# A change to a kernel

A Trainium2 kernel in raw Bass. Each change is traced through the code before it is run; then its result is given, and at the end why.

## The inputs

From the reference program:

~~~python
kernel_name = 'mk_adj_resnorm_d2_adj_r2_7e97f9'
_drawn_inputs = setup_inputs
def setup_inputs(seed: int=0):
    np.random.seed(seed)
    _w = jnp.asarray
    def _rec_inputs():
        import jax
        import jax.numpy as jnp
        _gk = jax.random.key(seed)
        x = -0.000929 + 1 * jax.random.normal(jax.random.fold_in(_gk, 1), (8192, 64), jnp.float32)
        _w = (1.0 + jnp.arange(8192, dtype=jnp.float32)) ** (-0.5)
        _w = _w / _w.mean()
        _pij = jnp.clip(0.000244141 * _w[:, None] * _w[None, :], 0.0, 1.0)
        _a = jax.random.uniform(jax.random.fold_in(_gk, 2), (8192, 8192)) < _pij
        _af = _a.astype(jnp.float32)
        adj = _af
        return (x, adj)
    x, adj = _rec_inputs()
    def _L0_gnn_setup():
        import jax, jax.numpy as jnp
        import numpy as np
        N, D_IN, D_OUT = (8192, 64, 64)
        AVG_DEG = 32.0
        L2_EPS = 1e-12
        key = jax.random.key(seed)
        kx, ka, kw, kb = jax.random.split(key, 4)
        X = jax.random.normal(kx, (N, D_IN), dtype=jnp.float32)
        adj = (jax.random.uniform(ka, (N, N)) < AVG_DEG / N).astype(jnp.float32)
        bound = 1.0 / np.sqrt(2 * D_IN)
        W = jax.random.uniform(kw, (2 * D_IN, D_OUT), dtype=jnp.float32, minval=-bound, maxval=bound)
        b = jax.random.uniform(kb, (D_OUT,), dtype=jnp.float32, minval=-bound, maxval=bound)
        return {'X': X, 'adj': adj, 'W': W, 'b': b}
    _L0_gnn_all = _L0_gnn_setup()
    _L0_gnn_in = {k: v for k, v in _L0_gnn_all.items() if k in ('W', 'b')}
    del _L0_gnn_all
    def _L1_gnn_setup():
        import jax, jax.numpy as jnp
        import numpy as np
        HOP = 2
        N = 8192
        HIDDEN = 64
        key = jax.random.key(seed)
        k1, k2, k3 = jax.random.split(key, 3)
        user_embs = jax.random.normal(k1, (N, HIDDEN), dtype=jnp.float32)
        adj = jax.random.uniform(k2, (N, N), dtype=jnp.float32)
        limit = float(np.sqrt(6.0 / (2 * HIDDEN + HIDDEN)))
        W = jax.random.uniform(k3, (HOP, 2 * HIDDEN, HIDDEN), dtype=jnp.float32, minval=-limit, maxval=limit)
        return {'user_embs': user_embs, 'adj': adj, 'W': W}
    _L1_gnn_all = _L1_gnn_setup()
    _L1_gnn_in = {k: v for k, v in _L1_gnn_all.items() if k in ('W',)}
    del _L1_gnn_all
    return {'x': x, 'adj': adj, 'L0_gnn_W': _L0_gnn_in['W'], 'L0_gnn_b': _L0_gnn_in['b'], 'L1_gnn_W': _L1_gnn_in['W']}
def setup_inputs(seed=0):
    import zlib
    import numpy as np
    out = dict(_drawn_inputs(seed))
    spreads = {}
    factors = {}
    for name, (base, spread) in spreads.items():
        noise = np.random.default_rng([zlib.crc32(name.encode()), seed]).standard_normal(out[name].shape)
        drawn = base * np.exp(spread * noise) if base else spread * noise
        out[name] = jnp.asarray(drawn.astype(out[name].dtype))
    for name, factor in factors.items():
        out[name] = (out[name] * factor).astype(out[name].dtype)
    return out
~~~

## The kernel

This version passes the check below. Parts that the changes do not touch are left out, as marked.

~~~python
from contextlib import ExitStack
import concourse.bass as bass
from concourse import mybir
ALU = mybir.AluOpType
ACT = mybir.ActivationFunctionType
AX = mybir.AxisListType
F32 = mybir.dt.float32
BF16 = mybir.dt.bfloat16
F8 = mybir.dt.float8e4
F32R = mybir.dt.float32r
U8 = mybir.dt.uint8
U32 = mybir.dt.uint32
P = 128
N = 8192
D = 64
BLK = 1024
NB = N // BLK
TB = BLK // P
HALF = BLK // 2
QH = TB // 2
NW = BLK // 16
STEPS = 2 * NB
ALL = STEPS * NB
XHI, XMID, XLO, YLO, YHI, YMID, PARTS = 0, 64, 128, 192, 256, 320, 384
GROUPS = 3
# ... lines 26 to 29 left out
LAST_ROWS = [7, 0, 6, 1, 5, 2, 4, 3]
ROWS = list(range(NB - 1, -1, -1)) + LAST_ROWS
def halves(row, col, one, two):
    return [(row, col, h, one, two) for h in range(2)]
def unit_order():
    units = []
    for row, col, one, two in [(6, 6, 1, 0), (5, 5, 1, 0), (7, 7, 1, 0), (6, 7, 1, 0), (5, 6, 1, 0), (5, 7, 1, 0),
                               (6, 7, 0, 1), (5, 7, 0, 1), (4, 4, 1, 0), (5, 6, 0, 1)]:
        units += halves(row, col, one, two)
    for row in range(4, -1, -1):
        if row < 4:
            units += halves(row, row, 1, 0)
        for col in range(NB - 1, row, -1):
            units += halves(row, col, 1, 1)
    for row in LAST_ROWS:
        for col in list(range(1, row + 1)) + [0]:
            units += halves(row, col, 0, 1)
# ... lines 47 to 52 stand in the diff
    sums = []
    if one:
        sums.append(("one", row))
    if two:
        sums.append(("two" if col > row else "low", row))
    return sums
OPENED, CLOSED = {}, {}
for _u, _unit in enumerate(UNITS):
# ... lines 61 to 69 left out
def acc_of(sum):
    kind, row = sum
    return ACC_ONE[row] if kind == "one" else ACC_TWO if kind == "two" else LAST_ROWS.index(row) % 3
def saved_before(sum, h):
    least = 0
    for (other, half), count in SAVED.items():
        if half == h and acc_of(other) == acc_of(sum) and CLOSED[other, half] < OPENED[sum, h]:
            least = max(least, count)
    return least
def last_of(k):
    kind = "one" if k < NB else "low"
    return CLOSED[(kind, ROWS[k]), 1]
OWN_AFTER = [6, 9, 15] + [min(last_of(k) + 2, NU - 1) for k in range(3, 2 * NB)]
UPPER_AFTER = [None, 16, 21] + [last_of(k) + 2 for k in range(3, NB)]
TURN_AFTER = [3, 7, 11, 17] + [last_of(k) + 3 for k in range(3, 2 * NB - 1)]
# ... lines 85 to 95 left out
LN_EPS = 1e-5
L2_EPS = 1e-12
def gnn_kernel(nc, x, adj, w0, b0, w1, out):
    adj_t = adj.rearrange("(j q p) (i c) -> j i p q c", q=TB, p=P, c=BLK)
    out_t = out.rearrange("(j t p) d -> j p t d", t=TB, p=P)
    with ExitStack() as ctx:
        def sb(name, shape, dt):
            return ctx.enter_context(nc.sbuf_tensor(name, shape, dt))
        def psum(name, shape, dt):
            return ctx.enter_context(nc.psum_tensor(name, shape, dt))
        def sem(name):
            return ctx.enter_context(nc.semaphore(name))
        packed_at = -(-nc.sbuf_base // 32) * 32
        packed = sb("packed", [P, NB * NB * 2 * TB * NW], U8)
        def place():
            return -(-nc.sbuf_base // 32) * 32
        def over(name, at, shape):
            return nc.alloc_sbuf_tensor_at(name, shape, F32R, offset=at)
        wide_at = place()
        raw = sb("raw", [P, 4, 2 * BLK], F32)
        marks = sb("marks", [P, 2, QH, BLK], F8)
        planes = sb("planes", [P, 2, TB, HALF], F8)
        wide = over("wide", wide_at, [P, AHEAD, TB, HALF])
        feats, feats_at = [], []
        for g in range(GROUPS):
            feats_at.append(place())
            feats.append(sb(f"feats{g}", [P, N // P, P], BF16))
        row_bytes = TB * P * 4
        y_high = sb("y_high", [P, 4, TB, P], F32R)
# ... lines 125 to 129 left out
        def pair_of(high, mid, low, J):
            return high[:, J - 4] if J >= 4 else mid[:, J - 2] if J >= 2 else low[:, J]
        def y_pair(J):
            return pair_of(y_high, y_mid, y_low, J)
        def x2_pair(J):
            return pair_of(x2_high, x2_mid, x2_low, J)
        zpart = sb("zpart", [P, NB, TB * D], F32)
        agg = [sb(f"agg{g}", [P, BLK], F32) for g in range(GROUPS)]
        featT = sb("featT", [P, HALF], F32)
        src = sb("src", [P, TB * D], F32)
        z = sb("z", [P, TB * D], F32)
        twos = sb("twos", [P, 2, TB * 4, NW], U8)
        kept_y = twos[:, 0].rearrange("p a n -> p (a n)").bitcast(F32)
        sq = agg[0][:, 0:TB * D]
        rest = agg[1][:, 0:TB * D]
        nonzero = sb("nonzero", [P, NB * TB, NB], F32)
        result = nc.alloc_sbuf_tensor_at("result", [P, 2, TB * D], F32, offset=packed_at + 2 * TB * NW)
# ... lines 147 to 157 stand in the diff
        w_y_self = w_own[:, 4 * D:6 * D].rearrange("p (n c) -> p n c", n=2)
        w_x2_self = w_own[:, 6 * D:8 * D].rearrange("p (n c) -> p n c", n=2)
        w_a0 = sb("w_a0", [P, D], F32)
# ... lines 161 to 166 stand in the diff
        root = sb("root", [P, TB], F32)
        minus_half = sb("minus_half", [P, TB], F32)
        ones = sb("ones", [P, 1], F32)
        worth = sb("worth", [P, QH], F32)
        wrong = sb("wrong", [1, 1], F32)
        wrong_int = sb("wrong_int", [1, 1], mybir.dt.int32)
        general = packed[:, :].bitcast(F32)
# ... lines 174 to 177 left out
        ps_epi = psum("ps_epi", [P, HALF], F32)
        banks = [ps_epi, ps_pack]
        consts = sem("consts")
# ... lines 181 to 196 left out
        x2_ready = sem("x2_ready")
# ... lines 198 to 200 left out
        epi_filled = sem("epi_filled")
        epi_drained = sem("epi_drained")
        chain = sem("chain")
        half_chain = [sem(f"half_chain{n}") for n in range(2)]
        stat_ready = sem("stat_ready")
# ... lines 206 to 212 stand in the diff
        unit_done = sem("unit_done")
        sums_saved = sem("sums_saved")
        turned = sem("turned")
        turn_saved = sem("turn_saved")
        own_weighed = sem("own_weighed")
        own_read = sem("own_read")
        upper_weighed = sem("upper_weighed")
        upper_read = sem("upper_read")
        tanh_done = sem("tanh_done")
        masked_y = sem("masked_y")
        masked_x2 = sem("masked_x2")
        pair_step = sem("pair_step")
        y_pair_ready = sem("y_pair_ready")
        y7_step = sem("y7_step")
        y7_scaled = sem("y7_scaled")
        y_summed = sem("y_summed")
        summed = sem("summed")
# ... lines 230 to 249 left out
        def tiles(ap):
            return ap.rearrange("p (t d) -> p t d", d=D)
        def spread(ap):
            return ap.unsqueeze(2).to_broadcast([P, TB, D])
        def part(J, col):
            return feats[col // P][:, bass.ds(J * TB, TB), col % P:col % P + D]
        def bytes_of(J, I, h):
            width = TB * NW
            return packed[:, bass.ds(((J * NB + I) * 2 + h) * width, width)]
        def words_of(J, I, h):
            width = TB * NW
            ap = packed[:, bass.ds(((J * NB + I) * 2 + h) * width, width)].bitcast(U32)
            return ap.rearrange("p (a n) -> p a n", a=TB)
# ... lines 263 to 269 stand in the diff
        CHUNKS = N // BLK
        g_base = [3, 3 + GC[0] * NT, 3 + (GC[0] + GC[1]) * NT]
        def unless_binary(eng):
            eng.wait_ge(checked, CHECK)
            return eng.value_load(wrong_int[:, :], min_val=0, max_val=1 << 24)
        def load_x(eng, I):
            eng.dma_start(tiles(zpart[:, I, :]), x[I * BLK:(I + 1) * BLK, :].rearrange("(t p) d -> p t d", p=P)
# ... lines 277 to 279 left out
        def _(sp):
            weights = [
                (w_self[0:D, 0, 0:D], w0[0:D, :]), (w_self[0:D, 0, D:2 * D], w0[D:2 * D, :]),
                (w_self[D:P, 1, 0:D], w0[0:D, :]), (w_self[D:P, 1, D:2 * D], w0[D:2 * D, :]),
# ... lines 284 to 290 stand in the diff
            ]
            for J in range(NB):
                for k, I in enumerate(ORDERS[J]):
                    for u in range(4):
# ... lines 295 to 305 left out
            for m, J in enumerate(LAST_ROWS):
                sp.wait_ge(out_ready, m + 1)
                sp.dma_start(out_t[J], tiles(result[:, m % 2])).then_inc(out_stored[m % 2], 16)
# ... lines 309 to 328 left out
        def _(act):
            load_x(act, ORDERS[0][0])
            def count_step(J, s):
                k, h = divmod(s, 2)
                for u in (2 * h, 2 * h + 1):
                    act.wait_ge(marked, J * 4 * NB + (4 * k + u + 1))
                    for q in range(2):
                        words = raw[:, u, q * BLK:(q + 1) * BLK]
                        tile, I = J * TB + (2 * u + q), ORDERS[J][k]
                        ins = act.activation(words, words.bitcast(U32), ACT.Sign,
                                             accum_out=nonzero[:, tile:tile + 1, I])
                    ins.then_inc(counted, 1)
            def save_acc(J, h):
# ... lines 342 to 345 left out
                for g in range(GROUPS):
                    ins = act.activation(agg[g][:, h * HALF:(h + 1) * HALF], acc[g][:, h, :], ACT.Copy, scale=0.5)
                ins.then_inc(acc_saved, 1)
            def save_own(J):
                act.wait_ge(epi_filled, USES_1 * J + 1)
                act.activation(featT[:, :], ps_epi[:, :], ACT.Copy).then_inc(epi_drained, 1)
# ... lines 352 to 360 left out
            def low_bits(u):
                act.wait_ge(twos_ready, u + 1)
                if u >= AHEAD:
                    act.wait_ge(unit_done, u - AHEAD + 1)
                elif u == AHEAD - 1:
                    act.wait_ge(product_done, ALL)
# ... lines 367 to 373 stand in the diff
                    act.wait_ge(own_weighed, 2 * k)
                act.activation(featT[:, :], ps_epi[:, :], ACT.Copy).then_inc(turn_saved, 1)
            def save_sum(key):
                (kind, row), h = key
                act.wait_ge(unit_done, CLOSED[key] + 1)
                k = NB - 1 - row if kind != "low" else NB + LAST_ROWS.index(row)
                if kind == "one":
                    target = agg[1]
                    if k > 0:
                        act.wait_ge(own_weighed, 2 * k)
                elif kind == "two":
                    target = agg[0]
                    if k > 1:
                        act.wait_ge(upper_weighed, k - 1)
                else:
                    target = agg[k % 2]
# ... lines 390 to 393 left out
                act.activation(target[:, h * HALF:(h + 1) * HALF], acc[acc_of((kind, row))][:, h, :], ACT.Copy,
# ... lines 395 to 399 left out
            for u in range(NU + AHEAD + 8):
                if u < NU:
                    low_bits(u)
                for k in range(2 * NB):
                    if TURN_AFTER[k] + 3 == u:
# ... lines 405 to 416 left out
        def _(pool):
# ... lines 418 to 420 left out
            for q in range(QH):
                for half in range(2):
                    pool.wait_ge(bits_ready, 1 + 2 * q + half)
                    pool.affine_select(out=pow2[:, q, :], in_=pow2[:, q, :], compare_op=ALU.not_equal,
                                       fill=float(2 ** (2 * q + half)) / 2, base=-half * NW,
                                       pattern=[[-1, NW]], channel_multiplier=1).then_inc(bits_ready, 1)
# ... lines 427 to 431 left out
            def deviation(n, cols=slice(0, TB)):
                pool.wait_ge(stat_ready, n)
                pool.tensor_scalar(stat[:, cols], stat[:, cols], 1.0 / D, LN_EPS, ALU.mult, ALU.add).then_inc(pool_step, 1)
# ... lines 435 to 438 left out
                pool.tensor_tensor(root[:, cols], stat[:, cols], minus_half[:, cols], ALU.pow).then_inc(root_ready, 1)
            pool.memset(feats[YHI // P][:, :, :], 0.0).then_inc(consts, 1)
            pool.memset(minus_half[:, :], -0.5).then_inc(consts, 1)
            pool.memset(ident[:, :], 0.0).then_inc(consts, 1)
# ... lines 443 to 451 stand in the diff
            for half in range(2):
                normal(2 * NB - 1 + half, slice(TB // 2 * half, TB // 2 * (half + 1)))
            for half in range(2):
# ... lines 455 to 511 stand in the diff
                    pool.wait_ge(steps, value)
                    pool.tensor_tensor(root[:, 0:1], stat[:, 0:1], minus_half[:, 0:1], ALU.pow).then_inc(rooted, 1)
                with pool.Fori(0, NT) as J:
                    general_power(J * GC[0] + (g_base[0] + 12))
# ... lines 516 to 519 left out
        def _(pe):
            def pack(J, s):
# ... lines 522 to 527 left out
                for a in range(TB):
                    for q in range(QH):
                        mm = pe.matmul(ps_pack[:, a * NW:(a + 1) * NW], marks[:, h, q, a * P:(a + 1) * P],
                                       pow2[:, q, :], start=q == 0, stop=q == QH - 1)
                mm.then_inc(pack_done, 1)
            def multiply(I, h, groups, start, opens=()):
                pass_wait(pe)
                for a in range(TB):
                    for g in groups:
                        mm = pe.matmul(acc[g][:, h, :], feats[g][:, I * TB + a, :], planes[:, h, a, :],
                                       start=(start or g in opens) and a == 0, stop=a == TB - 1,
                                       skip_group_check=True)
                return mm
            def turn(J):
                pe.wait_ge(consts, CONSTS)
# ... lines 543 to 545 left out
                for pair in range(4):
                    mm = pe.transpose(ps_epi[:, pair * P:(pair + 1) * P], zpart[:, J, pair * P:(pair + 1) * P],
                                      ident[:, :])
                mm.then_inc(epi_filled, 1)
            def weigh(bank, first_tile, count, products, width):
                pe.wait_ge(weights_landed, WEIGHTS)
                pass_wait(pe)
                for t in range(count):
                    tile = first_tile + t
                    rows = slice(tile * P, (tile + 1) * P)
                    turned = featT[:, tile // 2 * P:(tile // 2 + 1) * P]
                    for n, (lhs, w, col) in enumerate(products):
                        at = t * width + col
                        sums, weights = (turned, w[:, tile % 2]) if lhs is None else (lhs[:, rows], w)
                        mm = pe.matmul(bank[:, at:at + weights.shape[1]], sums, weights, start=n == 0,
                                       stop=n == len(products) - 1, skip_group_check=True)
                mm.then_inc(epi_filled, 1)
            ONE = [(None, w_self, 0), (agg[2], w_y[:, :], 2 * D), (agg[0], w_a0[:, :], D), (agg[1], w_a1[:, :], D)]
            def weigh_tile(J, t):
                pe.wait_ge(acc_saved, 2 * J + 1 + t // 4)
                pe.wait_ge(epi_drained, USES_1 * J + 1 + t)
                weigh(ps_epi, t, 1, ONE, 3 * D)
            def block_one(J):
                order = ORDERS[J]
                opening = order.index(0)
                for s in range(STEPS):
                    k, h = divmod(s, 2)
                    I = order[k]
# ... lines 574 to 583 left out
                    if J == 0 and k == opening:
                        pe.wait_ge(consts, CONSTS)
# ... lines 586 to 597 left out
            for pair in range(4):
                pe.wait_ge(acc_saved, 2 * NB - 1 + pair // 2)
                if pair == 1:
                    pe.wait_ge(pack_saved, ALL)
                pe.wait_ge(epi_drained, EPI_END - 4 + max(0, pair - 1))
                weigh(banks[pair % 2], 2 * pair, 2, ONE, 3 * D)
            def check_sums():
# ... lines 605 to 607 left out
                pe.wait_ge(checked, 3)
                pe.matmul(ps_pack[0:1, 0:ALL], ones[:, :], packsum[:, :], start=True, stop=False)
                counts = nonzero[:, :, :].rearrange("p (j h q) i -> p q j i h", j=NB, h=2)
                for q in range(QH):
                    mm = pe.matmul(ps_pack[0:1, 0:ALL], worth[:, q:q + 1], counts[:, q], start=False,
# ... lines 613 to 634 stand in the diff
                else:
                    pe.wait_ge(own_read, k)
                for half in range(2):
                    pe.wait_ge(sums_saved, SAVED[(kind, ROWS[k]), half])
                    for t in range(4):
                        tile = 4 * half + t
                        at = ps_pack[:, tile * D:(tile + 1) * D]
                        pe.matmul(at, featT[:, tile // 2 * P:(tile // 2 + 1) * P], w_of[:, tile % 2], start=True,
                                  stop=False, skip_group_check=True)
                        mm = pe.matmul(at, sums[:, tile * P:(tile + 1) * P], w[:, :], start=False, stop=True,
                                       skip_group_check=True)
                    mm.then_inc(own_weighed, 1)
            def weigh_upper(k):
                turns = sum(1 for at in TURN_AFTER if at < UPPER_AFTER[k])
                pe.wait_ge(turn_saved, turns)
                if k > 1:
                    pe.wait_ge(upper_read, k - 1)
# ... lines 652 to 658 stand in the diff
                row, col, h, one, two = UNITS[u]
                pe.wait_ge(high_ready, u + 1)
                pe.wait_ge(low_ready, u + 1)
                for key in sums_of(UNITS[u]):
                    if key[0] == "one":
                        if col == 7:
                            pe.wait_ge(y7_step, 4)
                        else:
                            pe.wait_ge(y_pair_ready, 3 if col >= 4 else 7 - col)
                    else:
                        pe.wait_ge(x2_ready, NB - col)
# ... lines 670 to 676 left out
                    pair = y_pair(col) if key[0] == "one" else x2_pair(col)
                    for a in range(TB):
                        mm = pe.matmul(acc[acc_of(key)][:, h, :], pair[:, a, :], wide[:, u % AHEAD, a, :],
                                       start=begins and a == 0, stop=a == TB - 1, skip_group_check=True)
                mm.then_inc(unit_done, 1)
            for u in range(NU):
# ... lines 683 to 685 left out
                for k in range(2 * NB):
                    if OWN_AFTER[k] == u:
                        weigh_own(k)
                    if k < NB and UPPER_AFTER[k] == u:
                        weigh_upper(k)
                    if TURN_AFTER[k] == u:
                        turn_own(k)
            with pe.If(unless_binary(pe) > 0):
# ... lines 694 to 696 left out
                for L in range(3):
                    with pe.Fori(0, NT) as J:
                        m = J + L * NT
                        for c in range(CHUNKS):
# ... lines 701 to 706 left out
                            for a in range(TB):
                                mm = pe.transpose(acc[0][:, a // 4, (a % 4) * P:(a % 4 + 1) * P],
                                                  raw[:, c % 2, a * P:(a + 1) * P], ident[:, :])
                            mm.then_inc(turned_chunk, 1)
                            pe.wait_ge(saved_chunk, m * CHUNKS + (c + 2))
                            pass_wait(pe)
                            for a in range(TB):
                                mm = pe.matmul(ps_epi[:, 0:D + 1], agg[0][:, a * P:(a + 1) * P],
                                               features[L][:, c * TB + a, :], start=c + a == 0,
                                               stop=c == CHUNKS - 1 and a == TB - 1)
                            mm.then_inc(added_chunk, 1)
                        at = J * GC[L] + g_base[L]
                        pe.wait_ge(steps, at + 2)
                        pass_wait(pe)
                        pe.transpose(ps_pack[0:D, 0:P], z[:, 0:D], ident[:, :])
                        pe.transpose(ps_pack[0:D, P:2 * P], src[:, 0:D], ident[:, :]).then_inc(small_done, 1)
                        pe.wait_ge(steps, at + 3)
                        pass_wait(pe)
                        if L == 0:
                            pe.matmul(acc[1][:, 0, 0:2 * D], featT[0:D, P:2 * P], w_self[0:D, 0, :], start=True, stop=True)
                            pe.matmul(acc[1][:, 0, D:2 * D], featT[0:D, 0:P], w_a0[0:D, :], start=False, stop=True,
                                      skip_group_check=True).then_inc(small_done, 1)
                        else:
                            w, w_of = (w_y, w_y_self) if L == 1 else (w_x2, w_x2_self)
                            pe.matmul(acc[1][:, 0, 0:D], featT[0:D, P:2 * P], w_of[0:D, 0, :], start=True, stop=False)
# ... lines 732 to 734 left out
        def _(dve):
            def mark(J, s, pair):
                k, h = divmod(s, 2)
                u = 2 * h + pair
# ... lines 739 to 741 left out
                out_ap = marks[:, h, 2 * pair:2 * pair + 2, :].rearrange("p q c -> p (q c)")
                dve.tensor_scalar(out_ap.bitcast(U8), raw[:, u, :], 1.0, 64.0, ALU.is_equal,
                                  ALU.mult).then_inc(marked, 1)
            def save_pack(J, s, I):
                dve.wait_ge(pack_done, J * STEPS + (s + 1))
                dve.tensor_scalar(bytes_of(J, I, s % 2), ps_pack[:, :], 1.0, None, ALU.mult, ALU.add,
                                  accum_out=packsum[:, bass.ds((J * NB + I) * 2 + s % 2, 1)]).then_inc(pack_saved, 1)
            def expand(J, I, h, used, wide=None):
                if used is not None:
                    dve.wait_ge(product_done, used)
                    pass_wait(dve)
                words = words_of(J, I, h)
                wide = planes[:, h, :, :].bitcast(U32) if wide is None else wide
                for bit in range(8):
                    shift, op = (6 - bit, ALU.logical_shift_left) if bit < 7 else (1, ALU.logical_shift_right)
                    ins = dve.tensor_scalar(wide[:, :, bit * NW // 4:(bit + 1) * NW // 4], words, shift,
                                            0x40404040, op, ALU.bitwise_and)
                ins.then_inc(planes_ready, 1)
            def split_three(J, whole, col, low_col, n, done):
                hi, mid, low = (part(J, c) for c in (col, col + D, low_col))
                dve.tensor_copy(hi, tiles(whole)).then_inc(split, 1)
                dve.wait_ge(split, 3 * n + 1)
                dve.tensor_tensor(tiles(rest), tiles(whole), hi, ALU.subtract).then_inc(split, 1)
                dve.wait_ge(split, 3 * n + 2)
                dve.tensor_copy(mid, tiles(rest)).then_inc(split, 1)
                dve.wait_ge(split, 3 * n + 3)
                dve.tensor_tensor(low, tiles(rest), mid, ALU.subtract).then_inc(done, 1)
            def split_x(k):
                I = ORDERS[0][k]
                dve.wait_ge(xin_landed[I], 16)
                split_three(I, zpart[:, I, :], XHI, XLO, k, x_ready)
            def degrees(J):
                dve.wait_ge(counted, 4 * NB * (J + 1))
                dve.tensor_reduce(rdeg[:, :], nonzero[:, J * TB:(J + 1) * TB, :], AX.X, ALU.add).then_inc(degree_step, 1)
                dve.wait_ge(degree_step, 3 * J + 1)
                dve.tensor_scalar(rdeg[:, :], rdeg[:, :], 1.0, 1.0, ALU.add, ALU.max).then_inc(degree_step, 1)
# ... lines 778 to 780 left out
            def keep_own(J):
                dve.tensor_copy(src[:, :], zpart[:, J, :]).then_inc(src_kept, 1)
                dve.wait_ge(src_kept, J + 1)
            def drain(J, first, count, use, bank=ps_epi):
# ... lines 785 to 787 left out
                for n in range(count):
                    t = first + n
                    dve.scalar_tensor_tensor(z[:, t * D:(t + 1) * D], ps[:, n, D:2 * D], rdeg[:, t:t + 1],
                                             bias[:, :], ALU.mult, ALU.add).then_inc(biased, 1)
                dve.tensor_copy(tiles(zpart[:, J, cols]), ps[:, :, 2 * D:3 * D])
                dve.wait_ge(biased, J * TB + first + count)
                dve.tensor_tensor(tiles(z[:, cols]), tiles(z[:, cols]), ps[:, :, 0:D], ALU.add).then_inc(epi_drained, 1)
            def finish_one(J, n, half=None):
                first, count = (0, TB) if half is None else (half * TB // 2, TB // 2)
                t = slice(first, first + count)
                zt, sqt, xt = tiles(z[:, :])[:, t], tiles(sq)[:, t], tiles(src[:, :])[:, t]
                signal, base = (chain, C1 * J) if half is None else (half_chain[half], 0)
                def wide_of(ap):
                    return ap[:, t].unsqueeze(2).to_broadcast([P, count, D])
                if n == 1:
                    dve.wait_ge(epi_drained, USES_1 * (J + 1) if half is None else EPI_END - 2 + 2 * half)
                    dve.scalar_tensor_tensor(sqt, zt, 0.0, zt, ALU.max, ALU.mult).then_inc(signal, 1)
                elif n == 2:
                    dve.wait_ge(signal, base + 1)
                    dve.tensor_reduce(stat[:, t], sqt, AX.X, ALU.add).then_inc(stat_ready, 1)
                elif n == 3:
                    dve.wait_ge(root_ready, 2 * J + 1 + (half or 0))
                    dve.scalar_tensor_tensor(zt, zt, 0.0, wide_of(root[:, :]), ALU.max, ALU.mult).then_inc(signal, 1)
                elif n == 4:
                    dve.wait_ge(signal, base + 2)
                    dve.tensor_tensor(zt, zt, xt, ALU.add).then_inc(signal, 1)
                elif n == 5:
                    dve.wait_ge(signal, base + 3)
                    dve.tensor_reduce(mean[:, t], zt, AX.X, ALU.add).then_inc(signal, 1)
                elif n == 6:
                    dve.wait_ge(signal, base + 4)
                    dve.scalar_tensor_tensor(zt, wide_of(mean[:, :]), -1.0 / D, zt, ALU.mult, ALU.add).then_inc(signal, 1)
                elif n == 7:
                    dve.wait_ge(signal, base + 5)
                    dve.tensor_tensor(sqt, zt, zt, ALU.mult).then_inc(signal, 1)
                elif n == 8:
                    dve.wait_ge(signal, base + 6)
                    dve.tensor_reduce(stat[:, t], sqt, AX.X, ALU.add).then_inc(stat_ready, 1)
                else:
                    dve.wait_ge(root_ready, 2 * J + 2 if half is None else 2 * J + 3 + half)
                    dve.tensor_tensor(zt, zt, wide_of(root[:, :]), ALU.mult).then_inc(y7_scaled if half == 1 else y_ready, 1)
            def keep_y(J):
# ... lines 830 to 837 stand in the diff
                order = ORDERS[J]
                for s in range(STEPS):
                    n = J * STEPS + s
                    if n + 2 < ALL:
# ... lines 842 to 854 left out
                    if J > 0:
# ... lines 856 to 860 left out
                        if s == 12:
                            dve.wait_ge(y_ready, J)
                            split_three(J - 1, z[:, :], YHI, YLO, NB + J - 1, x1_ready)
                            if J > 4:
                                keep_y(J - 1)
            dve.memset(feats[YLO // P][:, :, YLO % P:YLO % P + D], 0.0).then_inc(lo_zeroed, 1)
            for pair in range(2):
                mark(0, 0, pair)
            split_x(0)
            save_pack(0, 0, 7)
            dve.wait_ge(pack_saved, 1)
            expand(0, 7, 0, None)
            for pair in range(2):
                mark(0, 1, pair)
# ... lines 875 to 886 stand in the diff
                elif u == 0:
                    dve.wait_ge(y_pair_ready, 3)
                words = words_of(row, col, h)
                room = twos[:, u % 2].rearrange("p (a g) n -> p a (g n)", a=TB).bitcast(U32)
                for g in range(4):
# ... lines 892 to 897 stand in the diff
                    dve.wait_ge(unit_done, u - AHEAD + 1)
                elif u == AHEAD - 1:
                    dve.wait_ge(product_done, ALL)
# ... lines 901 to 907 stand in the diff
                high_bits(u)
            degrees(NB - 1)
            keep_own(NB - 1)
            two_bits(0)
# ... lines 912 to 914 left out
            for pair in range(2):
                drain(NB - 1, 2 * pair, 2, EPI_END - 3 + pair, banks[pair])
            for n in range(1, 3):
                finish_one(NB - 1, n, 0)
            for pair in range(2, 4):
                drain(NB - 1, 2 * pair, 2, EPI_END - 3 + pair, banks[pair - 2])
# ... lines 921 to 927 left out
            dve.wait_ge(y_ready, NB)
            dve.tensor_scalar(rest[:, 0:HALF // 2].bitcast(U32), z[:, 0:HALF // 2].bitcast(U32), HIGH_PARTS, None,
                              ALU.bitwise_and).then_inc(y7_step, 1)
            dve.wait_ge(y7_scaled, 1)
# ... lines 932 to 939 stand in the diff
                                  apply_absolute_value=True).then_inc(checked, 1)
                dve.wait_ge(checked, 4)
                dve.tensor_copy(wrong_int[:, :], wrong[:, :]).then_inc(checked, 1)
                dve.wait_ge(checked, 5)
                dve.sem_inc(checked, 1)
            def add_own(k):
                J = ROWS[k]
                into = z[:, :] if k < NB else result[:, k % 2]
                if 0 < k < NB:
                    dve.wait_ge(x2_ready, k)
                if k >= NB + 2:
                    dve.wait_ge(out_stored[k % 2], 16 * ((k - NB) // 2))
                if k >= NB:
                    dve.wait_ge(unit_done, OPENED[("low", LAST_ROWS[0]), 0])
                dve.wait_ge(own_weighed, 2 * k + 2)
                if k == NB:
                    dve.tensor_copy(into, ps_pack[:, :]).then_inc(own_read, 1)
                else:
                    if k > NB:
                        dve.wait_ge(upper_read, NB - 1 - J)
                    dve.tensor_tensor(into, ps_pack[:, :], zpart[:, J, :], ALU.add).then_inc(own_read, 1)
            def keep_upper(k):
                dve.wait_ge(upper_weighed, k)
                dve.wait_ge(own_read, k + 1)
                dve.tensor_copy(zpart[:, ROWS[k], :], ps_epi[:, :]).then_inc(upper_read, 1)
            def keep_x2(k):
                dve.wait_ge(tanh_done, k + 1)
                if k > 0:
# ... lines 968 to 977 stand in the diff
                    dve.wait_ge(normed, count + n)
                if n == 0:
                    dve.wait_ge(x1_sum_ready, k - NB + 1)
                    dve.wait_ge(tanh_done, k + 1)
                    ins = dve.tensor_tensor(r, r, x1_sum, ALU.add)
                elif n == 1:
                    dve.sem_inc(x1_used, 1)
                    ins = dve.tensor_reduce(mean[:, :], tiles(r), AX.X, ALU.add)
                elif n == 2:
                    ins = dve.tensor_scalar(mean[:, :], mean[:, :], -1.0 / D, None, ALU.mult)
                elif n == 3:
                    ins = dve.tensor_tensor(tiles(r), tiles(r), spread(mean[:, :]), ALU.add)
                elif n == 4:
                    ins = dve.tensor_tensor(sq_out, r, r, ALU.mult)
                elif n == 5:
                    ins = dve.tensor_reduce(stat[:, :], tiles(sq_out), AX.X, ALU.add)
                elif n == 6:
                    ins = dve.tensor_scalar(stat[:, :], stat[:, :], 1.0 / D, LN_EPS, ALU.mult, ALU.add)
                else:
                    dve.wait_ge(normed, count + 7)
                    dve.wait_ge(root_ready, k + 11)
                    dve.tensor_tensor(tiles(r), tiles(r), spread(root[:, :]), ALU.mult).then_inc(out_ready, 1)
                if n < 7:
                    ins.then_inc(normed, 1)
# ... lines 1002 to 1004 left out
            for u in range(5, NU + 16):
# ... lines 1006 to 1020 left out
                for k in range(2 * NB):
# ... lines 1022 to 1025 left out
                    if 0 < k < NB and max(ADD_AFTER[k], UPPER_AFTER[k] + 3) + 1 == u:
# ... lines 1027 to 1038 left out
            with dve.If(unless_binary(dve) > 0):
# ... lines 1040 to 1045 left out
                class General:
                    def __init__(self, base):
                        self.base, self.count = base, 0
                    def step(self, ins):
                        ins.then_inc(steps, 1)
# ... lines 1051 to 1053 left out
                zt, own, square = z[:, 0:D], src[:, 0:D], agg[2][:, 0:D]
                def general_norm(g, powers):
                    g.step(dve.tensor_reduce(mean[:, 0:1], zt, AX.X, ALU.add))
                    g.step(dve.tensor_scalar(mean[:, 0:1], mean[:, 0:1], -1.0 / D, None, ALU.mult))
                    g.step(dve.tensor_scalar(zt, zt, mean[:, 0:1], None, ALU.add))
                    g.step(dve.tensor_tensor(square, zt, zt, ALU.mult))
                    g.step(dve.tensor_reduce(stat[:, 0:1], square, AX.X, ALU.add))
                    g.step(dve.tensor_scalar(stat[:, 0:1], stat[:, 0:1], 1.0 / D, LN_EPS, ALU.mult, ALU.add))
                    dve.wait_ge(rooted, powers)
                    pass_wait(dve)
                    g.step(dve.tensor_scalar(zt, zt, root[:, 0:1], None, ALU.mult))
                for L in range(3):
                    with dve.Fori(0, NT) as J:
                        m = J + L * NT
                        for c in range(CHUNKS):
# ... lines 1069 to 1071 left out
                            dve.tensor_copy(agg[0][:, :], acc[0][:, :, :].rearrange("p b n -> p (b n)")
# ... lines 1073 to 1114 left out
def kernel(x, adj, L0_gnn_W, L0_gnn_b, L1_gnn_W):
# ... lines 1116 to 1121 left out
    ins = [nc.dram_tensor(name, a.shape, mybir.dt.from_np(a.dtype), kind="ExternalInput").ap()
# ... lines 1123 to 1126 left out
~~~

## The check

Each version is built for the chip and then run in the instruction-level simulator with its race detector on. The run must end, and the outputs must be finite and agree with the reference within bounds. A version can fail by a data race, a semaphore race, a deadlock, NaN or inf, wrong values, a read of memory that it has not written, or a refusal by the build. The simulator fills memory that was never written with NaN and refuses most reads of bytes that still belong to an earlier tile. The race detector takes semaphore waits and drains, with what follows from them, as order. Queue order serves between TensorE's matmuls and transposes, except in the row-tile case below; on another engine it does not order a compute instruction's write after an earlier compute instruction's read, whatever the distance. It also counts as data races, when nothing orders them, two engines on one PSUM bank and 32-partition quadrant, reads included; two matmuls from different row tiles of one tiling mode into one bank and quadrant; and two Pool instructions in which different Q7 cores both read or both write the same 16 partitions, the cores being counted from each operand's start partition. A wait on an engine's compute instruction covers its earlier compute instructions. Most reads of SBUF or PSUM bytes last written under another tensor's name are refused, padding included.

## Change 1, to the kernel above

~~~diff
--- before.py
+++ after.py
@@ -47,6 +47,7 @@
     return units
 UNITS = unit_order()
 NU = len(UNITS)
+THIRD = min(u for u, unit in enumerate(UNITS) if unit[4] and unit[1] <= unit[0])
 AHEAD = 3
 def sums_of(unit):
     row, col, h, one, two = unit
@@ -147,11 +148,22 @@
         y_sum = agg[2][:, 0:TB * D]
         y_kept = agg[2][:, TB * D:2 * TB * D]
         x2_kept = nonzero[:, :, :].rearrange("p t i -> p (t i)")
-        x1_sum = agg[2][:, 0:TB * D]
-        sq_out = agg[2][:, TB * D:2 * TB * D]
+        x1_sum = src[:, :]
+        sq_out = x2_kept
+        def twos_of(u):
+            if u < THIRD:
+                return twos[:, u % 2]
+            late = agg[2][:, :].bitcast(U8) if (u - THIRD) // 2 % 2 == 0 else twos[:, :, :, :].rearrange(
+                "p h a n -> p (h a n)")
+            return late.rearrange("p (h a n) -> p h a n", h=2, n=NW)[:, u % 2]
+        def twos_pair(u):
+            late = agg[2][:, :].bitcast(U32) if (u - THIRD) // 2 % 2 == 0 else twos[:, :, :, :].rearrange(
+                "p h a n -> p (h a n)").bitcast(U32)
+            return late.rearrange("p (a c) -> p a c", a=2 * TB)
         packsum = sb("packsum", [P, ALL], F32)
         pow2 = sb("pow2", [P, QH, NW], BF16)
         ident = sb("ident", [P, P], F32)
+        ident_r = sb("ident_r", [P, P], F32R)
         bias = sb("bias", [P, D], F32)
         w_own = sb("w_own", [P, 8 * D], F32)
         w_self = w_own[:, 0:4 * D].rearrange("p (n c) -> p n c", n=2)
@@ -161,6 +173,8 @@
         w_a1 = sb("w_a1", [P, 2 * D], F32)
         w_y = sb("w_y", [P, D], F32)
         w_x2 = sb("w_x2", [P, D], F32)
+        w_y_pair = sb("w_y_pair", [P, D], F32)
+        w_x2_pair = sb("w_x2_pair", [P, D], F32)
         rdeg = sb("rdeg", [P, TB], F32)
         mean = sb("mean", [P, TB], F32)
         stat = sb("stat", [P, TB], F32)
@@ -206,7 +220,8 @@
         pool_step = sem("pool_step")
         root_ready = sem("root_ready")
         y_ready = sem("y_ready")
-        own_ready = sem("own_ready")
+        ident_ready = sem("ident_ready")
+        y_step = sem("y_step")
         twos_ready = sem("twos_ready")
         high_ready = sem("high_ready")
         low_ready = sem("low_ready")
@@ -263,7 +278,7 @@
         C1 = 6
         BITS = 1 + 2 * QH
         CONSTS = 4
-        WEIGHTS = 16 * 17
+        WEIGHTS = 16 * 18
         GC = [22, 5, 12]
         CHECK = 6
         NT = N // P
@@ -284,7 +299,9 @@
                 (w_a0[0:D, :], w0[D:2 * D, :]), (w_a0[D:P, :], w0[D:2 * D, :]),
                 (w_a1[0:D, 0:D], w0[D:2 * D, :]), (w_a1[D:P, D:2 * D], w1[0, 0:D, :]),
                 (w_y[0:D, :], w1[0, 0:D, :]), (w_y[D:P, :], w1[0, 0:D, :]),
-                (w_x2[0:D, :], w1[1, 0:D, :]), (w_x2[D:P, :], w1[1, 0:D, :]),
+                (w_x2[0:D, :], w1[1, 0:D, :]),
+                (w_y_pair[:, :], w1[0, 0:D, :].unsqueeze(1).to_broadcast([D, 2, D])),
+                (w_x2_pair[:, :], w1[1, 0:D, :].unsqueeze(1).to_broadcast([D, 2, D])),
                 (w_y_self[0:D, 0, :], w1[0, D:2 * D, :]), (w_y_self[D:P, 1, :], w1[0, D:2 * D, :]),
                 (w_x2_self[0:D, 0, :], w1[1, D:2 * D, :]), (w_x2_self[D:P, 1, :], w1[1, D:2 * D, :]),
                 (bias[:, :], b0.rearrange("(a d) -> a d", a=1).to_broadcast([P, D])),
@@ -367,7 +384,7 @@
                 else:
                     act.wait_ge(counted, 2 * ALL)
                 out_ap = wide[:, u % AHEAD].rearrange("p a (g b n) -> p (a g) b n", b=2, n=NW)[:, :, 0, :]
-                act.activation(out_ap, twos[:, u % 2].bitcast(F8), ACT.Abs).then_inc(low_ready, 1)
+                act.activation(out_ap, twos_of(u).bitcast(F8), ACT.Abs).then_inc(low_ready, 1)
             def save_turned(k):
                 act.wait_ge(turned, k + 1)
                 if k > 0:
@@ -443,9 +460,6 @@
             pool.wait_ge(consts, 3)
             pool.affine_select(out=ident[:, :], in_=ident[:, :], compare_op=ALU.not_equal, fill=1.0,
                                base=0, pattern=[[-1, P]], channel_multiplier=1).then_inc(consts, 1)
-            def split_pair(pair, kept, whole, done):
-                pool.tensor_copy(pair[:, :, 0:D], tiles(kept)).then_inc(pair_step, 1)
-                pool.tensor_tensor(pair[:, :, D:2 * D], tiles(whole), tiles(kept), ALU.subtract).then_inc(done, 1)
             for J in range(NB - 1):
                 normal(2 * J + 1)
                 deviation(2 * J + 2)
@@ -455,57 +469,15 @@
                 deviation(2 * NB + 1 + half, slice(TB // 2 * half, TB // 2 * (half + 1)))
             pool.wait_ge(product_done, ALL)
             def add_pair(into, pair, done):
-                pool.tensor_tensor(tiles(into), pair[:, :, 0:D], pair[:, :, D:2 * D], ALU.add).then_inc(done, 1)
-            def own(k):
-                if k > 1:
-                    pool.wait_ge(turned, k)
-                J = ROWS[k]
-                if k < NB:
-                    pool.wait_ge(y_pair_ready, 3 if J >= 4 else 7 - J)
-                    add_pair(src[:, :], y_pair(J), own_ready)
-                else:
-                    pool.wait_ge(x2_ready, NB - J)
-                    add_pair(src[:, :], x2_pair(J), own_ready)
-            def convert_y(J):
-                n = 3 - J
-                if n > 0:
-                    pool.wait_ge(y_pair_ready, n + 3)
-                pool.tensor_tensor(tiles(y_sum), part(J, YHI), part(J, YMID), ALU.add).then_inc(summed, 1)
-                pool.wait_ge(summed, n + 1)
-                pool.tensor_tensor(tiles(y_sum), tiles(y_sum), part(J, YLO), ALU.add).then_inc(y_summed, 1)
-                pool.wait_ge(masked_y, n + 4)
-                split_pair(y_pair(J), y_kept, y_sum, y_pair_ready)
-            def split_x2(k):
-                pool.wait_ge(masked_x2, k + 1)
-                split_pair(x2_pair(7 - k), x2_kept, z[:, :], x2_ready)
+                pool.tensor_tensor(tiles(into), pair[:, :, 0:2 * D:2], pair[:, :, 1:2 * D:2], ALU.add).then_inc(done, 1)
             def sum_x1(k):
                 if k > NB:
                     pool.wait_ge(x1_used, k - NB)
                 add_pair(x1_sum, y_pair(ROWS[k]), x1_sum_ready)
-            own(1)
-            convert_y(3)
-            split_x2(0)
-            own(2)
-            split_x2(1)
-            convert_y(2)
-            own(3)
-            split_x2(2)
-            convert_y(1)
-            own(4)
-            split_x2(3)
-            convert_y(0)
-            for k in range(5, NB):
-                own(k)
-                split_x2(k - 1)
-            own(NB)
-            split_x2(NB - 1)
             pool.wait_ge(y_pair_ready, 7)
+            pool.wait_ge(turned, 1)
             for k in range(NB, 2 * NB):
                 sum_x1(k)
-                if k == NB:
-                    own(k + 1)
-                if k + 2 < 2 * NB:
-                    own(k + 2)
                 power(k + 11)
             with pool.If(unless_binary(pool) > 0):
                 def general_power(value):
@@ -613,22 +585,32 @@
                                    stop=q == QH - 1)
                 mm.then_inc(sums_ready, 1)
             def turn_own(k):
+                read = sum(1 for at in UPPER_AFTER if at is not None and at <= TURN_AFTER[k])
+                if read:
+                    pe.wait_ge(upper_read, read)
                 if k == 0:
                     pe.wait_ge(epi_drained, EPI_END)
                     pe.wait_ge(y7_scaled, 1)
                     pe.wait_ge(y_ready, NB)
+                    for pair in range(4):
+                        mm = pe.transpose(ps_epi[:, pair * P:(pair + 1) * P], z[:, pair * P:(pair + 1) * P], ident[:, :])
                 else:
-                    pe.wait_ge(own_ready, k)
+                    J = ROWS[k]
+                    pe.wait_ge(ident_ready, 1)
                     pe.wait_ge(turn_saved, k)
-                read = sum(1 for at in UPPER_AFTER if at is not None and at <= TURN_AFTER[k])
-                if read:
-                    pe.wait_ge(upper_read, read)
-                whole = z if k == 0 else src
-                for pair in range(4):
-                    mm = pe.transpose(ps_epi[:, pair * P:(pair + 1) * P], whole[:, pair * P:(pair + 1) * P], ident[:, :])
+                    if k < NB:
+                        pe.wait_ge(y_pair_ready, 3 if J >= 4 else 7 - J)
+                    else:
+                        pe.wait_ge(x2_ready, NB - J)
+                    own = y_pair(J) if k < NB else x2_pair(J)
+                    for pair in range(4):
+                        for n in range(2):
+                            mm = pe.matmul(ps_epi[:, pair * P:(pair + 1) * P],
+                                           own[:, 2 * pair:2 * pair + 2, :].rearrange("p t c -> p (t c)")[:, n:4 * D:2], ident_r[:, :],
+                                           start=n == 0, stop=n == 1, skip_group_check=True)
                 mm.then_inc(turned, 1)
             def weigh_own(k):
-                kind, w_of, w, sums = ("one", w_y_self, w_y, agg[1]) if k < NB else ("low", w_x2_self, w_x2, agg[k % 2])
+                kind, w_of, w, sums = ("one", w_y_self, w_y_pair, agg[1]) if k < NB else ("low", w_x2_self, w_x2_pair, agg[k % 2])
                 pe.wait_ge(turn_saved, k + 1)
                 if k == 0:
                     pe.wait_ge(checked, 4)
@@ -652,7 +634,7 @@
                 for half in range(2):
                     pe.wait_ge(sums_saved, SAVED[("two", ROWS[k]), half])
                 for tile in range(TB):
-                    mm = pe.matmul(ps_epi[:, tile * D:(tile + 1) * D], agg[0][:, tile * P:(tile + 1) * P], w_x2[:, :],
+                    mm = pe.matmul(ps_epi[:, tile * D:(tile + 1) * D], agg[0][:, tile * P:(tile + 1) * P], w_x2_pair[:, :],
                                    start=True, stop=True, skip_group_check=True)
                 mm.then_inc(upper_weighed, 1)
             def multiply_unit(u):
@@ -830,8 +812,8 @@
                 dve.tensor_scalar(kept_y.bitcast(U32), z[:, :].bitcast(U32), HIGH_PARTS, None,
                                   ALU.bitwise_and).then_inc(masked_y, 1)
                 dve.wait_ge(masked_y, J - 3)
-                dve.tensor_copy(y_pair(J)[:, :, 0:D], tiles(kept_y)).then_inc(pair_step, 1)
-                dve.tensor_tensor(y_pair(J)[:, :, D:2 * D], tiles(z[:, :]), tiles(kept_y),
+                dve.tensor_copy(y_pair(J)[:, :, 0:2 * D:2], tiles(kept_y)).then_inc(pair_step, 1)
+                dve.tensor_tensor(y_pair(J)[:, :, 1:2 * D:2], tiles(z[:, :]), tiles(kept_y),
                                   ALU.subtract).then_inc(y_pair_ready, 1)
             FINISH = {8: (1, 2), 9: (3, 4), 10: (5, 6), 11: (7, 8), 12: (9,)}
             def block_one(J):
@@ -875,12 +857,18 @@
             block_one(0)
             dve.memset(ones[:, :], 1.0).then_inc(checked, 1)
             dve.tensor_reduce(worth[:, :], pow2[:, :, :], AX.X, ALU.add).then_inc(checked, 1)
+            dve.wait_ge(consts, CONSTS)
+            dve.tensor_copy(ident_r[:, :], ident[:, :]).then_inc(ident_ready, 1)
             dve.wait_ge(checked, 2)
             dve.tensor_scalar(worth[:, :], worth[:, :], -2.0, None, ALU.mult).then_inc(checked, 1)
             for J in range(1, NB):
                 block_one(J)
             def two_bits(u):
                 row, col, h = UNITS[u][:3]
+                if u >= THIRD:
+                    if h == 0:
+                        two_bits_pair(u)
+                    return
                 if u >= 2:
                     dve.wait_ge(low_ready, u - 1)
                     dve.wait_ge(high_ready, u - 1)
@@ -892,6 +880,19 @@
                     ins = dve.tensor_scalar(room[:, :, g * NW // 4:(g + 1) * NW // 4], words, 6 - 2 * g, 0xC0C0C0C0,
                                             ALU.logical_shift_left, ALU.bitwise_and)
                 ins.then_inc(twos_ready, 1)
+            def two_bits_pair(u):
+                row, col = UNITS[u][:2]
+                if u > THIRD:
+                    dve.wait_ge(low_ready, u - 2)
+                    dve.wait_ge(high_ready, u - 2)
+                width = TB * NW
+                words = packed[:, (row * NB + col) * 2 * width:(row * NB + col + 1) * 2 * width].bitcast(U32).rearrange(
+                    "p (a n) -> p a n", a=2 * TB)
+                room = twos_pair(u)
+                for g in range(4):
+                    ins = dve.tensor_scalar(room[:, :, g * NW // 4:(g + 1) * NW // 4], words, 6 - 2 * g, 0xC0C0C0C0,
+                                            ALU.logical_shift_left, ALU.bitwise_and)
+                ins.then_inc(twos_ready, 2)
             def high_bits(u):
                 dve.wait_ge(twos_ready, u + 1)
                 if u >= AHEAD:
@@ -901,7 +902,7 @@
                 else:
                     dve.wait_ge(counted, 2 * ALL)
                 out_ap = wide[:, u % AHEAD].rearrange("p a (g b n) -> p (a g) b n", b=2, n=NW)[:, :, 1, :]
-                dve.tensor_scalar(out_ap, twos[:, u % 2], 128.0, 2.0, ALU.is_ge, ALU.mult).then_inc(high_ready, 1)
+                dve.tensor_scalar(out_ap, twos_of(u), 128.0, 2.0, ALU.is_ge, ALU.mult).then_inc(high_ready, 1)
             def expand_unit(u):
                 if u + 1 < NU:
                     two_bits(u + 1)
@@ -932,8 +933,8 @@
             dve.tensor_scalar(rest[:, HALF // 2:HALF].bitcast(U32), z[:, HALF // 2:HALF].bitcast(U32), HIGH_PARTS, None,
                               ALU.bitwise_and).then_inc(y7_step, 1)
             dve.wait_ge(y7_step, 2)
-            dve.tensor_copy(y_pair(7)[:, :, 0:D], tiles(rest)).then_inc(y7_step, 1)
-            dve.tensor_tensor(y_pair(7)[:, :, D:2 * D], tiles(z[:, :]), tiles(rest), ALU.subtract).then_inc(y7_step, 1)
+            dve.tensor_copy(y_pair(7)[:, :, 0:2 * D:2], tiles(rest)).then_inc(y7_step, 1)
+            dve.tensor_tensor(y_pair(7)[:, :, 1:2 * D:2], tiles(z[:, :]), tiles(rest), ALU.subtract).then_inc(y7_step, 1)
             def check_wrong():
                 dve.wait_ge(sums_ready, 1)
                 dve.tensor_reduce(wrong[:, :], ps_pack[0:1, 0:ALL], AX.X, ALU.max,
@@ -968,10 +969,22 @@
                     dve.wait_ge(x2_ready, k)
                 dve.tensor_scalar(x2_kept.bitcast(U32), z[:, :].bitcast(U32), HIGH_PARTS, None,
                                   ALU.bitwise_and).then_inc(masked_x2, 1)
+                dve.wait_ge(masked_x2, k + 1)
+                pair = x2_pair(ROWS[k])
+                dve.tensor_copy(pair[:, :, 0:2 * D:2], tiles(x2_kept)).then_inc(pair_step, 1)
+                dve.tensor_tensor(pair[:, :, 1:2 * D:2], tiles(z[:, :]), tiles(x2_kept), ALU.subtract).then_inc(x2_ready, 1)
             def keep_sum(J):
-                dve.wait_ge(y_summed, 4 - J)
+                n = 3 - J
+                dve.tensor_tensor(tiles(y_sum), part(J, YHI), part(J, YMID), ALU.add).then_inc(y_step, 1)
+                dve.wait_ge(y_step, 3 * n + 1)
+                dve.tensor_tensor(tiles(y_sum), tiles(y_sum), part(J, YLO), ALU.add).then_inc(y_step, 1)
+                dve.wait_ge(y_step, 3 * n + 2)
                 dve.tensor_scalar(y_kept.bitcast(U32), y_sum.bitcast(U32), HIGH_PARTS, None,
-                                  ALU.bitwise_and).then_inc(masked_y, 1)
+                                  ALU.bitwise_and).then_inc(y_step, 1)
+                dve.wait_ge(y_step, 3 * n + 3)
+                dve.tensor_copy(y_pair(J)[:, :, 0:2 * D:2], tiles(y_kept)).then_inc(pair_step, 1)
+                dve.tensor_tensor(y_pair(J)[:, :, 1:2 * D:2], tiles(y_sum), tiles(y_kept),
+                                  ALU.subtract).then_inc(y_pair_ready, 1)
             def finish_row(k, n):
                 r, count = result[:, k % 2], (k - NB) * 7
                 if 0 < n < 7:
~~~

### Trace

1. Hunks in order.
 - `THIRD`, the first unit with `two` and `col <= row`.
 - `x1_sum` moves from `agg[2]` to `src`, and `sq_out` to `x2_kept` (`nonzero`). New views `twos_of`/`twos_pair` lie over `agg[2]` and `twos`. New tensor `ident_r`.
 - New `w_y_pair`, `w_x2_pair`; `own_ready` goes, `ident_ready` and `y_step` come.
 - `WEIGHTS` goes from 17 to 18 loads; `w_x2[D:P]` is dropped.
 - ACT `low_bits` reads `twos_of(u)`.
 - Pool loses `split_pair`, `own`, `convert_y`, `split_x2`; `add_pair` reads even and odd columns.
 - PE `turn_own` uses two F32R matmuls per pair into `ps_epi`; `weigh_own` and `weigh_upper` take the pair weights.
 - DVE: `keep_y`, y7, `keep_x2`, `keep_sum` write interleaved pairs; `two_bits_pair` fills two units at once.

2. Unit numbers. The first list gives 10×2 = 20 units. Rows 4..0 give 6, 10, 12, 14, 16 = 58. So `THIRD` = 78. The low part has (8+1+7+2+6+3+5+4)×2 = 72 units, so `NU` = 150. 78 is even and `halves` emits h = 0, 1 in turn, so `u % 2 == h` and a pair starts at every even u. No dangling half remains at 149.

3. Layout of the pair. `packed[:, (row*NB+col)*2*width : +2*width]` is 1024 bytes, the two 512-byte blocks of `bytes_of`. As U32 it is 16 groups of 16 words. `twos_pair` is 4096 bytes, 16 groups of 64 words, with bit pair g at `g*16`. Groups 0..7 are the first 2048 bytes, which `twos_of` returns for h = 0 as [P, 32, 64]. This matches the old `(a g) n` order. `agg[2]` is 1024×4 = 4096 bytes and `twos` is 2×32×64 = 4096. The sizes close.

4. Does `result`, placed 1024 bytes into `packed`, hurt the wider read? It covers bytes 1024..5119, blocks (0,1)..(0,4). In the low part row 0 reads only (0,0), bytes 0..1023. The others were read before unit 78, and `add_own` waits `unit_done` for 78 first. No overlap.

5. Buffer reuse. u = 78 writes `agg[2]`. u = 80 writes all of `twos` after `low_ready` and `high_ready` ≥ 78, so units 76 and 77 are consumed. u = 82 rewrites `agg[2]` after ≥ 80, so units 78 and 79 are consumed. The last pair, u = 148, waits 146. `high_bits` is DVE's own reader and `high_ready` covers it.
 `twos_ready` is 78 after unit 77, then 80: `low_bits(78)` wants 79, `low_bits(79)` wants 80. `two_bits(80)` comes before `high_bits(79)` and needs only work of units up to 77; no cycle.

6. At u = 78 there is no wait. Could `y_sum`/`y_kept` in `agg[2]` still be read? Their last reader is the subtract of `keep_sum(0)`, which raises `y_pair_ready` to 7. PE unit 62, (0,0), waits for 7, and DVE's `high_bits(65)` waits `unit_done` 63, long before. The level-one matmuls that read `agg[2]` precede the drains. Closed.

7. `keep_sum`. Each call adds 3 to `y_step` and waits 3n+1, 3n+2, 3n+3; with J = 3, 2, 1, 0 the waits are 1..3, 4..6, 7..9, 10..12. Inside a call each read after write is ordered. Does `keep_sum(2)` overwrite `y_sum` while the subtract of `keep_sum(3)` reads it, the old wait on `y_pair_ready` being gone? The call sites are left out. In the passing order `keep_x2(1)` waited `x2_ready` 1, which Pool gave only after `convert_y(3)`, needing `keep_sum(3)`; and `convert_y(2)`, needed by `keep_sum(2)`, came after `split_x2(1)`, needing `keep_x2(1)`. So `keep_x2(1)` lies between the two calls, and its new `dve.wait_ge(masked_x2, k + 1)` is on a later DVE instruction and covers the earlier ones.
 For later calls, `high_bits(u)` waits on DVE's own `twos_ready` from the previous iteration, and the blocks first needed stand at units 36, 48 and 62. Ordered unless two calls share neighbouring iterations, which nothing printed suggests.

8. `keep_x2` writes `x2_pair(ROWS[k])`, ROWS[k] = 7-k, as before. Its `x2_ready` protects `x2_kept` (wait `x2_ready` k next time) and `z` (`add_own` waits k). The places of `x2_high`, `x2_mid`, `x2_low` and `y_mid`, `y_low` are left out; PE's old reads of `feats` are behind `product_done` ALL, which DVE awaits at u = 2.

9. `sq_out` on `x2_kept`: `finish_row` of k = 8 could meet the reads of `keep_x2(7)`. `add_own(8)` waits `own_weighed` 18, which waits the saved sum of low row 7, whose col 0 unit waited `x2_ready` 8. Between rows, `normed` count+7 covers the reduce that reads `sq_out`. Closed.

10. `x1_sum` on `src`: Pool writes it after `turned` 1. `turn_own(0)` waited `y7_scaled` and `y_ready` NB, which follow the reads of `src` in `finish_one`. `y_pair_ready` 7 covers y7's pair too, as DVE wrote it earlier. Later sums wait `x1_used`, raised after `normed` count+1. The order holds.

11. `turn_own`. `own[:, 2*pair:2*pair+2, :]` flattens to 256 columns; `[n:256:2]` gives 128 columns (t, d), high for n = 0, rest for n = 1. Against `ident_r` the product is the transposed sum in the same (tile, feature) rows as before. `start` on n = 0 clears the bank's bits, but each pair's two matmuls are adjacent, so no open sum is lost: the Trainium skill (PSUM) says clearing touches bits, not data. Waits: k = 1 needs `y_pair_ready` 3; k = 4 at unit 28 needs 4, already needed at 26; k = 9 at unit 96 needs `x2_ready` 8, needed at 92. `turn_saved` k and `upper_read` guard `ps_epi`. `ident_r` is written after `consts` 4 and read after `ident_ready`. DVE raises it after block 0, with no later dependence.

12. Weights. The sums' partitions are now 2d and 2d+1, and `w_y_pair` row 2d+n is `w1[0, d]`: the source [64, 2, 64] walks in that order. Level one keeps `w_y`, whose feats are not interleaved. The list loses one load and gains two: 18. The destination is [128, 64] against [64, 2, 64], equal in elements and with partitions only in dim 0 of the SBUF side; whether the builder asks for equal shapes the Trainium skill does not say. `w_x2[D:P]` is unwritten, but `weigh_upper` and `weigh_own` no longer read it, and the general branch is skipped for 0/1 `adj`.

13. Space. Printed tensors before: 65536 packed, 49152 raw/marks/planes, 49152 feats, 16384 y_high, 16384 zpart, 12288 agg, 6144 featT/src/z, 4096 twos, 2048 nonzero, 1536 packsum/pow2/ident, 256 bias, 2048 w_own, 1280 other weights, about 288 small: 226592. With 512+256+256 more: 227616, under 229376 (224 KiB). The base and some lines are left out, so about 1.7 KiB is the most that is known to remain.

14. Weighing. No fault follows from the printed lines. Residual risks are the [64, 2, 64] load and the space at build, then unseen call sites. The riskiest new access is the write of `agg[2]` at u = 78, closed by `unit_done` 63 behind `y_pair_ready` 7. The forecast is that the version passes.

Verdict before the run: it passes the check (chance of passing: 75 in 100).

### Result

The version passed the check.

## Why change 1 passed

A near version deadlocked:

~~~text
DeadlockException: Deadlock detected!
simulate(): machine quiescent with 21 timeline(s) still parked — deadlock:
  core 0 I-12299: parked on SemWait { wait: SyncWait { sync_type: semaphore, id: 143, ant_name: Some("high_ready"), wait_mode: sem_ge_imm, wait_value: Some(78), wait_reg: None }, receive_overhead_ns: 12 }
  core 0 I-18040: parked on SemWait { wait: SyncWait { sync_type: semaphore, id: 143, ant_name: Some("high_ready"), wait_mode: sem_ge_imm, wait_value: Some(78), wait_reg: None }, receive_overhead_ns: 7 }
[cut]
~~~

From that version to this one:

~~~diff
--- before.py
+++ after.py
@@ -883,6 +883,7 @@
             def two_bits_pair(u):
                 row, col = UNITS[u][:2]
-                dve.wait_ge(low_ready, u - 2 if u > THIRD else u)
-                dve.wait_ge(high_ready, u - 2 if u > THIRD else u)
+                if u > THIRD:
+                    dve.wait_ge(low_ready, u - 2)
+                    dve.wait_ge(high_ready, u - 2)
                 width = TB * NW
                 words = packed[:, (row * NB + col) * 2 * width:(row * NB + col + 1) * 2 * width].bitcast(U32).rearrange(
~~~

The easiest break is the first pair, u = 78. At u = 77 the DVE loop calls `two_bits(u + 1)` before `high_bits(u)`, and both are DVE work. Before unit 77's `high_bits`, `high_ready` can only be 77.

This version puts the waits under `if u > THIRD:`, so u = 78 waits for neither reader. None is needed: at u = 78 `twos_pair` picks `agg[2]`, while units 76 and 77 are still in `twos`. The older contents of `agg[2]` are finished, because PE's unit 62 waits for `y_pair_ready` 7, and `high_bits(65)` waits for `unit_done` 63. At u = 80 the wait `u - 2` is 78: `high_bits(77)`, issued earlier on DVE, meets it for `high_ready`, and ACT's `low_bits(77)` meets it for `low_ready`.

In the near version `u - 2 if u > THIRD else u` makes DVE wait for `high_ready` 78 ahead of its own later instruction that raises it. The message shows two instructions, I-12299 and I-18040, parked on `high_ready` at 78. Likely one is this DVE wait and the other PE's `pe.wait_ge(high_ready, u + 1)` for unit 77; the message does not name engines. The rule, from the code and the message, is that an engine cannot pass a wait that only its own later instruction meets.

On a chip. No chip run of this version is shown, and a pass in the simulator leaves that open.

The trace in hindsight. The forecast was right. Steps 5 and 6 decided it: step 5 checks that each wait of `u - 2` covers the units last held in the buffer being refilled and finds no cycle at u = 80, and step 6 notes no wait at u = 78 and closes the older readers of `agg[2]`. The counts recompute: `THIRD` 78, `NU` 150, units 36, 48 and 62, 227616 bytes.

Steps 7 and 8 rested on left-out call sites and buffer places, and step 13 on a partial sum; step 12 left the builder's shape rule open. The result settles the [64, 2, 64] load, the space and the call order for this check.

To carry over. When a double buffer is refilled two units at a time, compare each refill's wait value with what the same engine has already issued, especially at the first refill, where the fresh buffer needs no wait on the previous units.
